# A change to a kernel

A Trainium2 kernel in raw Bass. Each change is traced through the code before it is run; then its result is given, and at the end why.

## The inputs

From the reference program:

~~~python
kernel_name = 'mk_xattn_ffn_d1_seqx_r2_9a7529'
~~~

The reference program's inputs, by name, type and shape:

~~~text
x: float32 [4, 1024, 512]
ctx_1024: float32 [4, 1024, 512]
L0_ffn_weight: float32 [512, 512]
~~~

## The kernel

This version passes the check below.

~~~python
from contextlib import ExitStack
import concourse.bass as bass
from concourse import mybir
ALU = mybir.AluOpType
ACT = mybir.ActivationFunctionType
AX_X = mybir.AxisListType.X
F32 = mybir.dt.float32
F32R = mybir.dt.float32r
BF16 = mybir.dt.bfloat16
P = 128
B, L, D = 4, 1024, 512
NT = L // P
NC = D // P
HD = D // 2
HALF = L // 2
HT = NT // 2
EPS = 1e-5
QPOS, QNEG = 7.0, -8.0
QMIN = 1e-5
ROUND = 1.5 * 2.0**23
CONSTS = 3 * 16
ITEMS = ([(j, P * j, HALF) for j in range(HT - 1)] + [(HT - 1, HALF - P, HALF + P)]
         + [(j, HALF, L) for j in range(HT - 1)] + [(HT - 1, HALF + P, L)] + [(j, P * j, L) for j in range(HT, NT)])
NI = len(ITEMS)
SLOTS = NT + 2
FRONT_A = [[(0, 5), (0, 6)], [(0, 7)], [(0, 9)], [(0, 10)], [(0, 11)], [], [], [],
           [(1, 0)], [(1, 2), (1, 3)]]
FRONT_B = [[], [(0, 8)], [], [], [], [], [], [],
           [(1, 1)], [(1, 4)]]
EARLY = 5
UNITS = [[], [], [0], [1], [2], [3, 4], [5, 6], [7], [], []]
POOL_UNITS = (4, 5)
NU = 2 * NC
AHEAD = 2
CUTS = (5, 3)
STATS_AHEAD = 4
def item_base(k):
    return sum(end - first for _, first, end in ITEMS[:k])
def item_of_tile(j, i):
    return next(k for k, (key, first, end) in enumerate(ITEMS) if key == j and first <= P * i < end)
def has_diagonal(k):
    return ITEMS[k][1] == P * ITEMS[k][0]
def diagonals_before(b, k):
    return NT * b + sum(has_diagonal(i) for i in range(k))
def build(nc, x_in, ctx_in, w_in, ident_in, had_in, mask_in, out):
    with ExitStack() as stack:
        def sb(name, shape, dt=F32):
            return stack.enter_context(nc.sbuf_tensor(name, shape, dt))
        def sem(name):
            return stack.enter_context(nc.semaphore(name))
        def bank(name):
            return stack.enter_context(nc.psum_tensor(name, [P, D], F32))
        ps_item = [bank(f"ps_item{i}") for i in range(2)]
        ps_att = [bank(f"ps_att{i}") for i in range(2)]
        ps_ut = bank("ps_ut")
        ps_had = bank("ps_had")
        ps_qt = stack.enter_context(nc.psum_tensor("ps_qt", [P, 2 * D], BF16))
        ps_ffn = bank("ps_ffn")
        ident = sb("ident", [P, P])
        ident_b = sb("ident_b", [P, P], BF16)
        had = sb("had", [P, P])
        had_r = sb("had_r", [P, 2, 2 * P], F32R)
        mask = sb("mask", [P, P])
        mean_scales = sb("mean_scales", [P, 2])
        minus_half = sb("minus_half", [P, 1])
        round_up = sb("round_up", [P, 1])
        eps = sb("eps", [P, 2])
        ones = sb("ones", [P, P])
        w_raw = sb("w_raw", [P, NC, D])
        w_abs = sb("w_abs", [P, NC])
        w_scale = sb("w_scale", [P, NC])
        w_thr = sb("w_thr", [P, NC])
        w_nthr = sb("w_nthr", [P, NC])
        w_below = sb("w_below", [P, NC, D], BF16)
        w_tern = sb("w_tern", [P, NC, D], BF16)
        w_diag = sb("w_diag", [P, NC, P])
        w_t = sb("w_t", [P, NC, D], BF16)
        w_row = sb("w_row", [P, D])
        kt_raw = sb("kt_raw", [P, NC, L])
        kt_hi = sb("kt_hi", [P, NC, L], F32R)
        kt_lo = sb("kt_lo", [P, NC, L], F32R)
        x_raw = sb("x_raw", [P, NT, D])
        q_hi = sb("q_hi", [P, NT, D], F32R)
        q_lo = sb("q_lo", [P, NT, D], F32R)
        a_hi = sb("a_hi", [P, item_base(NI)], F32R)
        a_lo = sb("a_lo", [P, item_base(NI)], F32R)
        q_full = sb("q_full", [P, 2, D])
        z = sb("z", [P, 4, D])
        u = sb("u", [P, 2, D])
        ut_hi = sb("ut_hi", [P, D], F32R)
        ut_lo = sb("ut_lo", [P, D], F32R)
        junk = sb("junk", [P, D])
        v = sb("v", [P, D])
        q_int = sb("q_int", [P, D], BF16)
        qt = sb("qt", [P, NC, P], BF16)
        y = sb("y", [P, 4, D])
        bn = sb("bn", [P, NT, 6])
        mv = sb("mv", [P, NT, 2])
        var_eps = sb("var_eps", [P, NT])
        rstd = sb("rstd", [P, NT])
        z_sum = sb("z_sum", [P, NT])
        z_mean = sb("z_mean", [P, NT, 2])
        z_sq = sb("z_sq", [P, NT])
        z_sq_eps = sb("z_sq_eps", [P, NT])
        z_rstd = sb("z_rstd", [P, NT])
        h_max = sb("h_max", [P, NT])
        h_top = sb("h_top", [P, NT])
        h_inv = sb("h_inv", [P, NT])
        q_inv = sb("q_inv", [P, NT])
        q_scale = sb("q_scale", [P, NT])
        const_in = sem("const_in")
        weight_in = [sem(f"weight_in{k}") for k in range(NC)]
        kt_in = [sem(f"kt_in{n}") for n in range(NU)]
        x_in_sem = [sem(f"x_in{j}") for j in range(NT)]
        stored = [sem(f"stored{i}") for i in range(4)]
        item_done = sem("item_done")
        att_done = sem("att_done")
        ut_done = sem("ut_done")
        had_done = sem("had_done")
        qt_done = sem("qt_done")
        ffn_done = sem("ffn_done")
        wt_done = sem("wt_done")
        w_row_sum = sem("w_row_sum")
        kt_hi_done = sem("kt_hi_done")
        w_abs_done = sem("w_abs_done")
        w_diag_done = sem("w_diag_done")
        w_row_done = sem("w_row_done")
        wt_copied = sem("wt_copied")
        item_hi = sem("item_hi")
        q_hi_done = sem("q_hi_done")
        sq_done = sem("sq_done")
        ut_hi_done = sem("ut_hi_done")
        v_done = sem("v_done")
        had_r_done = sem("had_r_done")
        ones_done = sem("ones_done")
        ident_b_done = sem("ident_b_done")
        kt_lo_done = [sem(f"kt_lo_done{half}") for half in range(2)]
        masked = sem("masked")
        item_lo = sem("item_lo")
        bn_done = sem("bn_done")
        mv_done = sem("mv_done")
        q_done = sem("q_done")
        z_done = sem("z_done")
        z_mean_done = sem("z_mean_done")
        lower_done = sem("lower_done")
        ut_lo_done = sem("ut_lo_done")
        max_done = sem("max_done")
        top_done = sem("top_done")
        inv_done = sem("inv_done")
        q_inv_done = sem("q_inv_done")
        clipped = sem("clipped")
        qt_copied = sem("qt_copied")
        y_scaled = sem("y_scaled")
        w_scale_done = sem("w_scale_done")
        w_thr_done = sem("w_thr_done")
        w_below_done = sem("w_below_done")
        w_tern_done = sem("w_tern_done")
        pool_const = sem("pool_const")
        var_eps_done = sem("var_eps_done")
        rstd_done = sem("rstd_done")
        q_lo_done = sem("q_lo_done")
        x_sum_done = sem("x_sum_done")
        upper_done = sem("upper_done")
        z_eps_done = sem("z_eps_done")
        z_rstd_done = sem("z_rstd_done")
        y_done = sem("y_done")
        kt_chunks = ctx_in.rearrange("b (c p) t -> p (b c) t", p=P)
        w_rows = w_in.rearrange("(k p) i -> p k i", p=P)
        x_rows = x_in.rearrange("b (j p) d -> p (b j) d", p=P)
        out_rows = out.rearrange("b (j p) d -> p (b j) d", p=P)
        def f32(ap):
            return ap.bitcast(F32)
        def unit(n):
            half, c = divmod(n, NC)
            return c, slice(HALF * half, HALF * half + HALF)
        def item_parts(k):
            _, first, end = ITEMS[k]
            cols = slice(item_base(k), item_base(k + 1))
            return ps_item[k % 2][:, 0:end - first], a_hi[:, cols], a_lo[:, cols]
        wt_banks = [ps_qt[:], ps_had[:].bitcast(BF16)]
        block = stack.enter_context(nc.Block())
        @block.sync
        def _(sp):
            def load_kt(b, n):
                c, rows = unit(n)
                sp.dma_start(kt_raw[:, c:c + 1, rows], kt_chunks[:, bass.ds(NC * b + c, 1), rows]).then_inc(kt_in[n], 16)
            def load_x(b, j):
                sp.dma_start(x_raw[:, j:j + 1, :], x_rows[:, bass.ds(NT * b + j, 1), :]).then_inc(x_in_sem[j], 16)
            def batch(b, last):
                for s in range(SLOTS):
                    if not last and s < 2:
                        sp.wait_ge(kt_lo_done[s], NC * b + NC)
                        for n in range(NC * s, NC * s + NC):
                            load_kt(b + 1, n)
                    if not last and s < NT:
                        sp.wait_ge(z_done, NT * b + s + 1)
                        load_x(b + 1, s)
                    if s >= 3:
                        i = s - 3
                        sp.wait_ge(y_done, NT * b + i + 1)
                        sp.dma_start(out_rows[:, bass.ds(NT * b + i, 1), :], y[:, i % 4:i % 4 + 1, :]).then_inc(
                            stored[i % 4], 16)
                i = NT - 1
                sp.wait_ge(y_done, NT * b + i + 1)
                sp.dma_start(out_rows[:, bass.ds(NT * b + i, 1), :], y[:, i % 4:i % 4 + 1, :]).then_inc(
                    stored[i % 4], 16)
            for n in range(NC):
                load_kt(0, n)
            sp.dma_start(ident[:], ident_in).then_inc(const_in, 16)
            sp.dma_start(had[:], had_in).then_inc(const_in, 16)
            sp.dma_start(mask[:], mask_in).then_inc(const_in, 16)
            load_x(0, 0)
            for k in range(NC):
                sp.dma_start(w_raw[:, k:k + 1, :], w_rows[:, k:k + 1, :]).then_inc(weight_in[k], 16)
            for n in range(NC, NU):
                load_kt(0, n)
            load_x(0, 1)
            for j in range(2, NT):
                load_x(0, j)
            with sp.Fori(0, B - 1) as b:
                batch(b, False)
            batch(B - 1, True)
            for i in range(4):
                sp.wait_ge(stored[i], 16 * B * NT // 4)
        @block.tensor
        def _(pe):
            def item(b, k):
                j, first, end = ITEMS[k]
                ps = ps_item[k % 2]
                at_start = isinstance(b, int) and b == 0
                if not (at_start and k == 0):
                    pe.wait_ge(kt_lo_done[0], NC * b + NC)
                if end > HALF:
                    pe.wait_ge(kt_lo_done[1], NC * b + NC)
                if not (at_start and k < 2):
                    pe.wait_ge(item_lo, NI * b + k - 1)
                n = end - first
                steps = [(c, l, r) for l, r in ((kt_hi, kt_hi), (kt_hi, kt_lo), (kt_lo, kt_hi)) for c in range(NC)]
                for n_step, (c, l, r) in enumerate(steps):
                    if at_start and k == 0 and n_step < NC:
                        pe.wait_ge(kt_hi_done, c + 1)
                    elif at_start and k == 0 and n_step < 2 * NC:
                        pe.wait_ge(kt_lo_done[0], c + 1)
                    last = nc.tensor.matmul(ps[:, 0:n], l[:, c, P * j:P * j + P], r[:, c, first:end],
                                            start=(n_step == 0), stop=(n_step == len(steps) - 1))
                last.then_inc(item_done, 1)
            def attention(b, i, steps):
                if steps[0] == 0:
                    pe.wait_ge(item_lo, NI * b + max(item_of_tile(j, i) for j in range(i + 1)) + 1)
                    pe.wait_ge(q_lo_done, NT * b + i + 1)
                    pe.wait_ge(q_hi_done, NT * b + i + 1)
                for n in range(*steps):
                    j = n // 3
                    k = item_of_tile(j, i)
                    at = item_base(k) + P * i - ITEMS[k][1]
                    l, r = ((a_hi, q_hi), (a_hi, q_lo), (a_lo, q_hi))[n % 3]
                    last = nc.tensor.matmul(ps_att[i % 2][:], l[:, at:at + P], r[:, j, :],
                                            start=(n == 0), stop=(n == 3 * i + 2))
                if n == 3 * i + 2:
                    last.then_inc(att_done, 1)
            def transpose_u(b, i):
                pe.wait_ge(upper_done, NT * b + i + 1)
                pe.wait_ge(lower_done, NT * b + i + 1)
                for c in range(NC):
                    last = nc.tensor.transpose(ps_ut[:, P * c:P * c + P], u[:, i % 2, P * c:P * c + P], ident[:])
                last.then_inc(ut_done, 1)
            def hadamard(b, i):
                pe.wait_ge(ut_lo_done, NT * b + i + 1)
                for half in range(2):
                    out_cols = slice(2 * P * half, 2 * P * half + 2 * P)
                    for c in range(2):
                        cols = slice(P * (2 * half + c), P * (2 * half + c) + P)
                        nc.tensor.matmul(ps_had[:, out_cols], ut_hi[:, cols], had_r[:, c, :], start=(c == 0), stop=False)
                        last = nc.tensor.matmul(ps_had[:, out_cols], ut_lo[:, cols], had_r[:, c, :], start=False,
                                                stop=(c == 1))
                last.then_inc(had_done, 1)
            def transpose_q(b, i):
                pe.wait_ge(clipped, NT * b + i + 1)
                for c in range(NC):
                    last = nc.tensor.transpose(ps_qt[:, P * c:P * c + P], q_int[:, P * c:P * c + P], ident_b[:])
                last.then_inc(qt_done, 1)
            def ffn(b, i):
                pe.wait_ge(qt_copied, NT * b + i + 1)
                pe.wait_ge(y_scaled, NT * b + i)
                for c in range(NC):
                    last = nc.tensor.matmul(ps_ffn[:], qt[:, c, :], w_t[:, c, :], start=(c == 0), stop=(c == NC - 1))
                last.then_inc(ffn_done, 1)
            def front(b, items, last):
                for off, k in items:
                    if not (last and off):
                        item(b + off, k)
            def batch(b, last):
                for s in range(SLOTS):
                    total = 3 * (s + 1)
                    cuts = (total - sum(CUTS), total - CUTS[1], total) if 2 <= s < NT else (total, total, total)
                    if s == 0:
                        attention(b, s, (0, total))
                    front(b, FRONT_A[s], last)
                    if 0 < s < NT:
                        attention(b, s, (0, cuts[0]))
                    if 1 <= s <= NT:
                        transpose_u(b, s - 1)
                    if 2 <= s < NT:
                        attention(b, s, (cuts[0], cuts[1]))
                    if s >= 2:
                        transpose_q(b, s - 2)
                    if 2 <= s < NT:
                        attention(b, s, (cuts[1], cuts[2]))
                    front(b, FRONT_B[s], last)
                    if 1 <= s <= NT:
                        hadamard(b, s - 1)
                    if s >= 2:
                        ffn(b, s - 2)
            for k in range(4):
                item(0, k)
            for k in range(4, EARLY):
                item(0, k)
            pe.wait_ge(const_in, CONSTS)
            pe.wait_ge(ident_b_done, 1)
            pe.wait_ge(w_tern_done, NC)
            for c in range(NC):
                for k in range(NC):
                    last = nc.tensor.transpose(wt_banks[c // 2][:, D * (c % 2) + P * k:D * (c % 2) + P * k + P],
                                               w_tern[:, k, P * c:P * c + P], ident_b[:])
                if c % 2:
                    last.then_inc(wt_done, 1)
            pe.wait_ge(w_diag_done, NC)
            pe.wait_ge(ones_done, 1)
            for k in range(NC):
                last = nc.tensor.matmul(ps_ffn[:, P * k:P * k + P], ones[:], w_diag[:, k, :], start=True, stop=True)
            last.then_inc(w_row_sum, 1)
            pe.wait_ge(had_r_done, 4)
            with pe.Fori(0, B - 1) as b:
                batch(b, False)
            batch(B - 1, True)
        @block.scalar
        def _(act):
            def split_kt(b, n):
                c, rows = unit(n)
                if not (isinstance(b, int) and b == 0):
                    act.wait_ge(item_done, NI * (b - 1) + (NI if n >= NC else NI - HT))
                act.wait_ge(kt_in[n], 16 * b + 16)
                nc.scalar.copy(kt_hi[:, c, rows], kt_raw[:, c, rows]).then_inc(kt_hi_done, 1)
            def item(b, k):
                ps, hi, _ = item_parts(k)
                if has_diagonal(k):
                    act.wait_ge(masked, diagonals_before(b, k) + 1)
                else:
                    act.wait_ge(item_done, NI * b + k + 1)
                nc.scalar.copy(hi, ps).then_inc(item_hi, 1)
            def values_hi(b, i):
                act.wait_ge(q_done, NT * b + i + 1)
                nc.scalar.copy(q_hi[:, i, :], q_full[:, i % 2, :]).then_inc(q_hi_done, 1)
            def square(b, i):
                act.wait_ge(z_mean_done, NT * b + i + 1)
                nc.scalar.activation(junk[:], z[:, i % 4, :], ACT.Square, bias=z_mean[:, i, 0:1],
                                     accum_out=z_sq[:, i:i + 1]).then_inc(sq_done, 1)
            def split_u(b, i):
                act.wait_ge(ut_done, NT * b + i + 1)
                nc.scalar.copy(ut_hi[:], ps_ut[:]).then_inc(ut_hi_done, 1)
            def quantise(b, i):
                act.wait_ge(q_inv_done, NT * b + i + 1)
                nc.scalar.activation(v[:], ps_had[:], ACT.Identity, bias=round_up[:],
                                     scale=q_inv[:, i:i + 1]).then_inc(v_done, 1)
            def front(b, items, last):
                for off, k in items:
                    if not (last and off):
                        item(b + off, k)
            def batch(b, last):
                for s in range(SLOTS):
                    if 1 <= s <= NT:
                        square(b, s - 1)
                    if s >= 2:
                        quantise(b, s - 2)
                    front(b, FRONT_A[s], last)
                    if 1 <= s <= NT:
                        split_u(b, s - 1)
                    if not last:
                        for n in UNITS[s]:
                            split_kt(b + 1, n)
                    if s + AHEAD < NT:
                        values_hi(b, s + AHEAD)
                    if s >= NT and not last:
                        values_hi(b + 1, s - NT)
                    front(b, FRONT_B[s], last)
            for n in range(NC):
                split_kt(0, n)
            act.wait_ge(const_in, CONSTS)
            for at, sign in ((had_r[:, 0, 0:P], 1.0), (had_r[:, 0, P:2 * P], 1.0), (had_r[:, 1, 0:P], 1.0),
                             (had_r[:, 1, P:2 * P], -1.0)):
                nc.scalar.activation(at, had[:], ACT.Copy, scale=sign).then_inc(had_r_done, 1)
            for k in range(NC):
                act.wait_ge(weight_in[k], 16)
                nc.scalar.activation(w_below[:, k, :], w_raw[:, k, :], ACT.Abs, accum_out=w_abs[:, k:k + 1]).then_inc(w_abs_done, 1)
            item(0, 0)
            for n in range(NC, NU):
                split_kt(0, n)
            item(0, 1)
            values_hi(0, 0)
            item(0, 2)
            act.wait_ge(w_scale_done, NC)
            for k in range(NC):
                nc.scalar.mul(w_diag[:, k, :], ident[:], w_scale[:, k:k + 1]).then_inc(w_diag_done, 1)
            item(0, 3)
            item(0, 4)
            values_hi(0, 1)
            for half in range(2):
                act.wait_ge(wt_done, half + 1)
                nc.scalar.copy(w_t[:, 2 * half:2 * half + 2, :].rearrange("p c o -> p (c o)"), wt_banks[half]).then_inc(wt_copied, 1)
            act.wait_ge(w_row_sum, 1)
            nc.scalar.copy(w_row[:], ps_ffn[:]).then_inc(w_row_done, 1)
            act.wait_ge(pool_const, 4)
            with act.Fori(0, B - 1) as b:
                batch(b, False)
            batch(B - 1, True)
        @block.vector
        def _(dve):
            def split_kt(b, n):
                c, rows = unit(n)
                dve.wait_ge(kt_hi_done, NU * b + n + 1)
                nc.vector.tensor_tensor(kt_lo[:, c, rows], kt_raw[:, c, rows], f32(kt_hi[:, c, rows]),
                                        ALU.subtract).then_inc(kt_lo_done[n // NC], 1)
            def mask_item(b, k):
                if has_diagonal(k):
                    ps = item_parts(k)[0]
                    dve.wait_ge(item_done, NI * b + k + 1)
                    nc.vector.tensor_tensor(ps[:, 0:P], ps[:, 0:P], mask[:], ALU.mult).then_inc(masked, 1)
            def split_item(b, k):
                ps, hi, lo = item_parts(k)
                dve.wait_ge(item_hi, NI * b + k + 1)
                nc.vector.tensor_tensor(lo, ps, f32(hi), ALU.subtract).then_inc(item_lo, 1)
            def item(b, k):
                mask_item(b, k)
                split_item(b, k)
            def statistics(b, i):
                dve.wait_ge(x_in_sem[i], 16 * b + 16)
                nc.vector.bn_stats(bn[:, i, :], x_raw[:, i, :])
            def mean_variance(i):
                nc.vector.bn_aggr(mv[:, i, :], bn[:, i, :]).then_inc(mv_done, 1)
            def values(b, i):
                dve.wait_ge(rstd_done, NT * b + i + 1)
                if not (isinstance(b, int) and b == 0 and i < 2):
                    dve.wait_ge(x_sum_done, NT * b + i - 1)
                nc.vector.tensor_scalar(q_full[:, i % 2, :], x_raw[:, i, :], mv[:, i, 0:1], rstd[:, i:i + 1],
                                        ALU.subtract, ALU.mult).then_inc(q_done, 1)
            def residual(b, i):
                dve.wait_ge(att_done, NT * b + i + 1)
                dve.wait_ge(x_sum_done, NT * b + i + 1)
                nc.vector.scalar_tensor_tensor(out=z[:, i % 4, :], in0=ps_att[i % 2][:], scalar=1.0, in1=x_raw[:, i, :],
                                               op0=ALU.mult, op1=ALU.add,
                                               accum_out=z_sum[:, i:i + 1]).then_inc(z_done, 1)
            def means(b, i):
                dve.wait_ge(z_done, NT * b + i + 1)
                nc.vector.tensor_scalar(z_mean[:, i, :], mean_scales[:], z_sum[:, i:i + 1], None,
                                        ALU.mult).then_inc(z_mean_done, 1)
            def lower_half(b, i):
                dve.wait_ge(z_mean_done, NT * b + i + 1)
                nc.vector.scalar_tensor_tensor(out=u[:, i % 2, 0:HD], in0=z[:, i % 4, 0:HD],
                                               scalar=z_mean[:, i, 1:2], in1=z[:, i % 4, HD:D],
                                               op0=ALU.subtract, op1=ALU.add).then_inc(lower_done, 1)
            def split_u(b, i):
                dve.wait_ge(ut_hi_done, NT * b + i + 1)
                nc.vector.tensor_tensor(ut_lo[:], ps_ut[:], f32(ut_hi[:]), ALU.subtract).then_inc(ut_lo_done, 1)
            def row_scale(b, i):
                at = slice(i, i + 1)
                dve.wait_ge(had_done, NT * b + i + 1)
                nc.vector.tensor_reduce(h_max[:, at], ps_had[:], AX_X, ALU.max,
                                        apply_absolute_value=True).then_inc(max_done, 1)
                dve.wait_ge(max_done, NT * b + i + 1)
                dve.wait_ge(z_rstd_done, NT * b + i + 1)
                nc.vector.tensor_scalar(h_top[:, at], h_max[:, at], z_rstd[:, at], QMIN, ALU.mult,
                                        ALU.max).then_inc(top_done, 1)
                dve.wait_ge(top_done, NT * b + i + 1)
                nc.vector.reciprocal(h_inv[:, at], h_top[:, at]).then_inc(inv_done, 1)
                nc.vector.tensor_scalar(q_scale[:, at], h_top[:, at], 1.0 / QPOS, None, ALU.mult)
                dve.wait_ge(inv_done, NT * b + i + 1)
                nc.vector.tensor_scalar(q_inv[:, at], h_inv[:, at], z_rstd[:, at], QPOS, ALU.mult,
                                        ALU.mult).then_inc(q_inv_done, 1)
            def clip(b, i):
                dve.wait_ge(v_done, NT * b + i + 1)
                nc.vector.tensor_scalar(q_int[:], v[:], ROUND, QPOS, ALU.subtract, ALU.min).then_inc(clipped, 1)
            def copy_qt(b, i):
                dve.wait_ge(qt_done, NT * b + i + 1)
                nc.vector.tensor_scalar(qt[:], ps_qt[:, 0:D].rearrange("p (c t) -> p c t", c=NC), QNEG, None,
                                        ALU.max).then_inc(qt_copied, 1)
            def scale_ffn(b, i):
                dve.wait_ge(ffn_done, NT * b + i + 1)
                dve.wait_ge(stored[i % 4], 16 * (2 * b + i // 4))
                nc.vector.scalar_tensor_tensor(out=y[:, i % 4, :], in0=ps_ffn[:], scalar=q_scale[:, i:i + 1],
                                               in1=w_row[:], op0=ALU.mult, op1=ALU.mult).then_inc(y_scaled, 1)
            def front(b, items, last):
                for off, k in items:
                    if not (last and off):
                        item(b + off, k)
            late_item = FRONT_B[NT][0][1]
            def batch(b, last):
                for s in range(SLOTS):
                    i = s + STATS_AHEAD
                    if s == 0:
                        residual(b, s)
                        statistics(b, i)
                        means(b, s)
                        values(b, s + AHEAD)
                        lower_half(b, s)
                    if s >= 2:
                        row_scale(b, s - 2)
                    if s == SLOTS - 1 and not last:
                        split_item(b + 1, late_item)
                    units = [n for n in UNITS[s - 1] if n not in POOL_UNITS] if s and not last else []
                    items = [(b + off, k) for off, k in FRONT_A[s] if not (last and off)]
                    if s < NT:
                        for item_of in items:
                            mask_item(*item_of)
                    for n in units:
                        split_kt(b + 1, n)
                    if s == SLOTS - 1 and items:
                        mask_item(*items[0])
                    if s >= 2:
                        clip(b, s - 2)
                    if s == NT and items:
                        mask_item(*items[0])
                    if HT <= s < SLOTS - 1:
                        scale_ffn(b, s - 3)
                    for n_item, item_of in enumerate(items):
                        if s == SLOTS - 1 and n_item:
                            mask_item(*item_of)
                        split_item(*item_of)
                    if s == SLOTS - 1:
                        scale_ffn(b, s - 3)
                    if s == 1:
                        residual(b, s)
                        means(b, s)
                    if 1 <= s <= NT:
                        split_u(b, s - 1)
                    if s >= 2:
                        copy_qt(b, s - 2)
                    if s == 3:
                        scale_ffn(b, s - 3)
                    if 0 < s and i < NT:
                        statistics(b, i)
                    elif 0 < s < NT and not last:
                        statistics(b + 1, i - NT)
                    if 2 <= s < NT:
                        residual(b, s)
                        means(b, s)
                    if 0 < s and s + AHEAD < NT:
                        values(b, s + AHEAD)
                    if s >= NT and not last:
                        values(b + 1, s - NT)
                    if 0 < s < NT:
                        lower_half(b, s)
                    if s == NT and not last:
                        mask_item(b + 1, late_item)
                    else:
                        front(b, FRONT_B[s], last)
                    if i < NT or (s < NT and not last):
                        mean_variance(i % NT)
                scale_ffn(b, NT - 1)
            nc.vector.memset(mean_scales[:, 0:1], -1.0 / D)
            nc.vector.memset(mean_scales[:, 1:2], 2.0 / D)
            nc.vector.memset(ones[:], 1.0).then_inc(ones_done, 1)
            for n in range(NC):
                split_kt(0, n)
            dve.wait_ge(const_in, CONSTS)
            nc.vector.tensor_copy(ident_b[:], ident[:]).then_inc(ident_b_done, 1)
            def first_statistics(i):
                dve.wait_ge(x_in_sem[i], 16)
                nc.vector.bn_stats(bn[:, i, :], x_raw[:, i, :]).then_inc(bn_done, 1)
                dve.wait_ge(bn_done, i + 1)
                mean_variance(i)
            def below(k):
                at = slice(k, k + 1)
                dve.wait_ge(w_abs_done, k + 1)
                nc.vector.tensor_scalar(w_scale[:, at], w_abs[:, at], 1.0 / D, QMIN, ALU.mult, ALU.max).then_inc(w_scale_done, 1)
                dve.wait_ge(w_scale_done, k + 1)
                nc.vector.tensor_scalar(w_nthr[:, at], w_scale[:, at], -0.5, None, ALU.mult).then_inc(w_thr_done, 1)
                nc.vector.tensor_scalar(w_thr[:, at], w_scale[:, at], 0.5, None, ALU.mult).then_inc(w_thr_done, 1)
                dve.wait_ge(w_thr_done, 2 * k + 2)
                nc.vector.tensor_scalar(w_below[:, k, :], w_raw[:, k, :], w_nthr[:, at], None, ALU.is_lt).then_inc(w_below_done, 1)
            def ternary(k):
                dve.wait_ge(w_below_done, k + 1)
                nc.vector.scalar_tensor_tensor(out=w_tern[:, k, :], in0=w_raw[:, k, :], scalar=w_thr[:, k:k + 1],
                                               in1=w_below[:, k, :], op0=ALU.is_gt, op1=ALU.subtract).then_inc(w_tern_done, 1)
            first_statistics(0)
            below(0)
            values(0, 0)
            ternary(0)
            below(1)
            mask_item(0, 0)
            ternary(1)
            split_item(0, 0)
            below(2)
            mask_item(0, 1)
            for n in range(NC, NU):
                if n not in POOL_UNITS:
                    split_kt(0, n)
            split_item(0, 1)
            ternary(2)
            item(0, 2)
            below(3)
            ternary(3)
            item(0, 3)
            first_statistics(1)
            item(0, 4)
            values(0, 1)
            first_statistics(2)
            first_statistics(3)
            with dve.Fori(0, B - 1) as b:
                batch(b, False)
            batch(B - 1, True)
        @block.gpsimd
        def _(pool):
            def norm(b, i):
                at = slice(i, i + 1)
                pool.wait_ge(mv_done, NT * b + i + 1)
                nc.gpsimd.tensor_tensor(var_eps[:, at], mv[:, i, 1:2], eps[:, 0:1], ALU.add).then_inc(var_eps_done, 1)
                pool.wait_ge(var_eps_done, NT * b + i + 1)
                nc.gpsimd.tensor_tensor(rstd[:, at], var_eps[:, at], minus_half[:], ALU.pow).then_inc(rstd_done, 1)
            def values_lo(b, i):
                pool.wait_ge(q_hi_done, NT * b + i + 1)
                nc.gpsimd.tensor_tensor(q_lo[:, i, :], q_full[:, i % 2, :], f32(q_hi[:, i, :]),
                                        ALU.subtract).then_inc(q_lo_done, 1)
            def split_kt(b, n):
                c, rows = unit(n)
                pool.wait_ge(kt_hi_done, NU * b + n + 1)
                nc.gpsimd.tensor_tensor(kt_lo[:, c, rows], kt_raw[:, c, rows], f32(kt_hi[:, c, rows]),
                                        ALU.subtract).then_inc(kt_lo_done[n // NC], 1)
            def x_sum(b, i):
                pool.wait_ge(q_done, NT * b + i + 1)
                nc.gpsimd.tensor_tensor(x_raw[:, i, :], x_raw[:, i, :], q_full[:, i % 2, :], ALU.add).then_inc(x_sum_done, 1)
            def upper_half(b, i):
                pool.wait_ge(z_done, NT * b + i + 1)
                nc.gpsimd.tensor_tensor(u[:, i % 2, HD:D], z[:, i % 4, 0:HD], z[:, i % 4, HD:D],
                                        ALU.subtract).then_inc(upper_done, 1)
            def norm_z(b, i):
                at = slice(i, i + 1)
                pool.wait_ge(sq_done, NT * b + i + 1)
                nc.gpsimd.tensor_tensor(z_sq_eps[:, at], z_sq[:, at], eps[:, 1:2], ALU.add).then_inc(z_eps_done, 1)
                pool.wait_ge(z_eps_done, NT * b + i + 1)
                nc.gpsimd.tensor_tensor(z_rstd[:, at], z_sq_eps[:, at], minus_half[:], ALU.pow).then_inc(z_rstd_done, 1)
            def add_z(b, i):
                pool.wait_ge(y_scaled, NT * b + i + 1)
                nc.gpsimd.tensor_tensor(y[:, i % 4, :], y[:, i % 4, :], z[:, i % 4, :], ALU.add).then_inc(y_done, 1)
            def batch(b, last):
                for s in range(SLOTS):
                    if s + AHEAD < NT:
                        norm(b, s + AHEAD)
                    if s >= NT and not last:
                        norm(b + 1, s - NT)
                    if s + 1 < NT:
                        values_lo(b, s + 1)
                        x_sum(b, s + 1)
                    if s == SLOTS - 1 and not last:
                        values_lo(b + 1, 0)
                        x_sum(b + 1, 0)
                    if s and not last:
                        for n in UNITS[s - 1]:
                            if n in POOL_UNITS:
                                split_kt(b + 1, n)
                    if s >= 3:
                        add_z(b, s - 3)
                    if s < NT:
                        upper_half(b, s)
                        norm_z(b, s)
                add_z(b, NT - 1)
            nc.gpsimd.memset(minus_half[:], -0.5).then_inc(pool_const, 1)
            nc.gpsimd.memset(round_up[:], ROUND).then_inc(pool_const, 1)
            nc.gpsimd.memset(eps[:, 0:1], EPS).then_inc(pool_const, 1)
            nc.gpsimd.memset(eps[:, 1:2], D * EPS).then_inc(pool_const, 1)
            pool.wait_ge(pool_const, 4)
            norm(0, 0)
            for n in POOL_UNITS:
                split_kt(0, n)
            values_lo(0, 0)
            x_sum(0, 0)
            norm(0, 1)
            with pool.Fori(0, B - 1) as b:
                batch(b, False)
            batch(B - 1, True)
def kernel(x, ctx_1024, L0_ffn_weight):
    import numpy as np
    import concourse.bacc as bacc
    from concourse import mybir as mb
    from concourse.bass_utils import run_bass_kernel_spmd
    had = np.ones((1, 1), np.float32)
    while had.shape[0] < P:
        had = np.block([[had, had], [had, -had]])
    arrays = {
        "x_dram": np.ascontiguousarray(x),
        "ctx_dram": np.ascontiguousarray(np.transpose(ctx_1024, (0, 2, 1))),
        "weight_dram": np.ascontiguousarray(L0_ffn_weight),
        "ident_dram": np.eye(P, dtype=np.float32),
        "had_dram": np.ascontiguousarray(had, dtype=np.float32),
        "mask_dram": np.triu(np.ones((P, P), np.float32)),
    }
    nc = bacc.Bacc("TRN2", target_bir_lowering=False, num_devices=1)
    args = [nc.dram_tensor(n, a.shape, mb.dt.from_np(a.dtype), kind="ExternalInput").ap() for n, a in arrays.items()]
    out = nc.dram_tensor("out_dram", (B, L, D), mb.dt.float32, kind="ExternalOutput").ap()
    build(nc, *args, out)
    r = run_bass_kernel_spmd(nc, [arrays], core_ids=[0])
    return r.results[0]["out_dram"]
~~~

## The check

Each version is built for the chip and then run in the instruction-level simulator with its race detector on. The run must end, and the outputs must be finite and agree with the reference within bounds. A version can fail by a data race, a semaphore race, a deadlock, NaN or inf, wrong values, a read of memory that it has not written, or a refusal by the build. The simulator fills memory that was never written with NaN and refuses most reads of bytes that still belong to an earlier tile.

## Change 1, to the kernel above

~~~diff
--- before.py
+++ after.py
@@ -151,6 +151,7 @@
         clipped = sem("clipped")
         qt_copied = sem("qt_copied")
         y_scaled = sem("y_scaled")
+        last_y_done = sem("last_y_done")
         w_scale_done = sem("w_scale_done")
         w_thr_done = sem("w_thr_done")
         w_below_done = sem("w_below_done")
@@ -201,7 +202,10 @@
                         sp.dma_start(out_rows[:, bass.ds(NT * b + i, 1), :], y[:, i % 4:i % 4 + 1, :]).then_inc(
                             stored[i % 4], 16)
                 i = NT - 1
-                sp.wait_ge(y_done, NT * b + i + 1)
+                if last:
+                    sp.wait_ge(last_y_done, 1)
+                else:
+                    sp.wait_ge(y_done, NT * b + i + 1)
                 sp.dma_start(out_rows[:, bass.ds(NT * b + i, 1), :], y[:, i % 4:i % 4 + 1, :]).then_inc(
                     stored[i % 4], 16)
             for n in range(NC):
@@ -300,6 +304,8 @@
                         attention(b, s, (0, cuts[0]))
                     if 1 <= s <= NT:
                         transpose_u(b, s - 1)
+                    if s == NT and last:
+                        hadamard(b, s - 1)
                     if 2 <= s < NT:
                         attention(b, s, (cuts[0], cuts[1]))
                     if s >= 2:
@@ -307,7 +313,7 @@
                     if 2 <= s < NT:
                         attention(b, s, (cuts[1], cuts[2]))
                     front(b, FRONT_B[s], last)
-                    if 1 <= s <= NT:
+                    if 1 <= s < NT or (s == NT and not last):
                         hadamard(b, s - 1)
                     if s >= 2:
                         ffn(b, s - 2)
@@ -370,10 +376,12 @@
                 for s in range(SLOTS):
                     if 1 <= s <= NT:
                         square(b, s - 1)
+                    if s == NT and last:
+                        split_u(b, s - 1)
                     if s >= 2:
                         quantise(b, s - 2)
                     front(b, FRONT_A[s], last)
-                    if 1 <= s <= NT:
+                    if 1 <= s < NT or (s == NT and not last):
                         split_u(b, s - 1)
                     if not last:
                         for n in UNITS[s]:
@@ -515,6 +523,8 @@
                         split_kt(b + 1, n)
                     if s == SLOTS - 1 and items:
                         mask_item(*items[0])
+                    if s == NT and last:
+                        split_u(b, s - 1)
                     if s >= 2:
                         clip(b, s - 2)
                     if s == NT and items:
@@ -530,7 +540,7 @@
                     if s == 1:
                         residual(b, s)
                         means(b, s)
-                    if 1 <= s <= NT:
+                    if 1 <= s < NT or (s == NT and not last):
                         split_u(b, s - 1)
                     if s >= 2:
                         copy_qt(b, s - 2)
@@ -556,6 +566,10 @@
                     if i < NT or (s < NT and not last):
                         mean_variance(i % NT)
                 scale_ffn(b, NT - 1)
+                if last:
+                    i = NT - 1
+                    dve.wait_ge(y_scaled, NT * b + i + 1)
+                    nc.vector.tensor_tensor(y[:, i % 4, :], y[:, i % 4, :], z[:, i % 4, :], ALU.add).then_inc(last_y_done, 1)
             nc.vector.memset(mean_scales[:, 0:1], -1.0 / D)
             nc.vector.memset(mean_scales[:, 1:2], 2.0 / D)
             nc.vector.memset(ones[:], 1.0).then_inc(ones_done, 1)
@@ -662,7 +676,8 @@
                     if s < NT:
                         upper_half(b, s)
                         norm_z(b, s)
-                add_z(b, NT - 1)
+                if not last:
+                    add_z(b, NT - 1)
             nc.gpsimd.memset(minus_half[:], -0.5).then_inc(pool_const, 1)
             nc.gpsimd.memset(round_up[:], ROUND).then_inc(pool_const, 1)
             nc.gpsimd.memset(eps[:, 0:1], EPS).then_inc(pool_const, 1)
~~~

### Trace

1. The hunks, in order.
 - A semaphore `last_y_done` is added.
 - `sp`, end of `batch`: in the last batch the final store waits on `last_y_done` >= 1 instead of `y_done`.
 - `pe`, s == 8, last batch: `hadamard(b, 7)` moves to just after `transpose_u(b, 7)`, ahead of `transpose_q(b, 6)`. This touches `ps_had`, `ut_hi`, `ut_lo`, `had_done`.
 - `act`, s == 8, last batch: `split_u(b, 7)` moves ahead of `quantise(b, 6)`. This touches `ps_ut`, `ut_hi`, `ut_hi_done`.
 - `dve`, s == 8, last batch: `split_u(b, 7)` moves ahead of `clip(b, 6)`. This touches `ps_ut`, `ut_lo`, `ut_lo_done`.
 - `dve`, end of the last batch: an add of `z` into `y` slot 3 is added, incrementing `last_y_done`.
 - `pool`: `add_z(b, 7)` is dropped in the last batch.

2. Final add and store. The last batch has b = 3, so NT*b + i + 1 = 32 for i = 7. `scale_ffn(3, 7)` writes `y[:, 3, :]` and raises `y_scaled` to 32. The new code has `dve.wait_ge(y_scaled, NT * b + i + 1)`, so the same-engine read of `y` waits for the write to complete. `z[:, 3, :]` comes from `residual(3, 7)`, and `means(3, 7)` had already waited for `z_done` 32 on this queue. All operands are SBUF F32 starting at partition 0, which VectorE accepts. This access is ordered.

3. Does anything still expect `y_done` 32? `sp` at s = 9 waits for i = 6, value 31. Pool at s = 9 runs `add_z(3, 6)`, which raises it to 31. The store of tile 7 waits for `last_y_done` 1, which has one increment in the whole program. `stored[3]` still receives 8 stores, total 128, matching `16 * B * NT // 4`. No count is missing.

4. Is there a cycle at s = 8 in the last batch? PE's `transpose_u(3, 7)` needs `upper_done` and `lower_done` at 32, both from s = 7. ACT runs `square(7)`, then `split_u(7)` on `ut_done` 32. DVE runs `row_scale(6)` first, needing `had_done` 31 (PE, end of s = 7) and `z_rstd_done` 31, then `split_u(7)` on `ut_hi_done` 32. PE's `hadamard(7)` takes `ut_lo_done` 32. ACT then runs `quantise(6)` on `q_inv_done` 31, DVE `clip(6)` on `v_done` 31, and PE `transpose_q(6)` on `clipped` 31. Every wait is met by something earlier on another queue, so no cycle forms.

5. `ut_hi` and `ut_lo` as single buffers. ACT overwrites `ut_hi` for tile 7 after `ut_done` 32, which comes from a transpose issued after `hadamard(6)`. The Trainium skill's TensorE page states that matmuls start and complete in program order, so `hadamard(6)` has finished reading. DVE overwrites `ut_lo` after `row_scale(6)` waited for `had_done` 31. Both hold.

6. `ps_ut` before `transpose_u(3, 7)` writes it. The readers for tile 6 are ACT `split_u(6)` and DVE `split_u(6)`, both at s = 7 in the old positions. DVE's read comes after ACT's through `ut_hi_done` 31, and PE's `hadamard(6)` waited for `ut_lo_done` 31 before this transpose. That pair is closed.

7. `ps_had`. Can `hadamard(3, 7)` write the bank before tile 6 has been read out? Two readers must be done: `row_scale(6)` on DVE with `tensor_reduce(h_max[:, at], ps_had[:], ...)`, and `quantise(6)` on ACT with `nc.scalar.activation(v[:], ps_had[:], ACT.Identity, ...)`.
 The DVE reader: `row_scale(6)` waits on `max_done` 31 itself, and `split_u(7)` follows it on the same queue before it increments `ut_lo_done`. That reader is ordered.

8. The ACT reader. In the earlier batches, and in the version before the change, ACT runs `quantise(s - 2)` before `split_u(s - 1)`, and DVE runs `clip(s - 2)`, with `dve.wait_ge(v_done, NT * b + i + 1)`, before its own `split_u(s - 1)`. Thus `ut_lo_done` 32 implied `v_done` 31. PE also ran `transpose_q(6)`, waiting on `clipped` 31, before `hadamard(7)`.
 All of these links are removed at s = 8 with b = 3. ACT now issues `split_u(7)`, then `quantise(6)`. DVE issues `split_u(7)`, then `clip(6)`. PE issues `hadamard(7)`, then `transpose_q(6)`.

9. Is another path left? `hadamard(7)` has one wait, `pe.wait_ge(ut_lo_done, NT * b + i + 1)`, value 32. Its producer is DVE `split_u(7)`, which waited for `ut_hi_done` 32, made by ACT before `quantise(6)` was issued. PE's earlier waits at s = 8 are `upper_done` and `lower_done` at 32, set from pool and DVE work at s = 7, where the latest consumed `v_done` is 30 (`clip(5)`). None names `v_done` 31 or `clipped` 31. Nothing orders PE's write of `ps_had` for tile 7 after ACT's read for tile 6.

10. Timing. `quantise(6)` may start once `q_inv_done` 31 is there and ACT is past its `split_u(7)`. From that same point DVE may run its `split_u(7)` and release `hadamard(7)`. The ACT read and the PE write can therefore overlap in one bank, all quadrants. The PSUM page says the hardware does not arbitrate such accesses and raises a collision. If PE wins outright, tile 6 is quantised from tile 7's data.

11. Remaining neighbours. `v[:]` written by `quantise(6)`: its reader `clip(5)` precedes `row_scale(6)` on DVE, and `transpose_q(5)` on PE had consumed `clipped` 30; `q_inv_done` 31 follows. `ps_qt` and `ps_ffn` keep their waits. At s = 9 `quantise(7)` reads `ps_had` after `row_scale(7)`, with no later Hadamard write. These places are sound.

12. Weighing. The store and add rework is ordered, and no deadlock appears. The single fault is the unordered pair on `ps_had`, met once, at s = 8 of the last batch: PE `hadamard(3, 7)` writing against ACT `quantise(3, 6)` reading. The missing order holds on every schedule, while wrong values depend on which side wins. The forecast is that the race detector reports a data race there.

Verdict before the run: it fails with a data race (chance of passing: 4 in 100).

### Result

The version failed with a data race.

~~~text
PsumBankConflict: PSUM bank conflict (core 0): PE WRITE(ps_had) and the earlier Activation READ(ps_had) both use PSUM bank 5, partitions 0-31, and nothing orders them: the earlier instruction is Activation instruction #222 and engine PE is only synchronized with Activation instructions through #221.
Prior Instruction I-1721 : ACT Activation wait:S[q_inv_done]>=31 out=[dt.float32@v_set:[[512, 128], [1, 512]]] in=[dt.float32@ps_had_set:[[512, 128], [1, 512]], dt.float32@round_up_set:[[1, 128], [1, 1]], dt.float32@q_inv_set+6:[[8, 128], [1, 1]], 0] func=ActivationFunctionType.Identity  update:S[v_done]++1
Current Instruction I-1396 :  PE Matmult wait:S[ut_lo_done]>=32 out=[dt.float32@ps_had_set:[[512, 128], [1, 256]]] in=[dt.float32r@had_r_set:[[512, 128], [1, 256]], dt.float32r@ut_hi_set:[[512, 128], [1, 128]]] start_tensor_calc=True stop_tensor_calc=False tile_size=(128, 128) tile_position=(0, 0) 
~~~

## Trying a fix

Step 9 found this fault: the printed PE write waits only for `ut_lo_done` 32, while the earlier Activation read of `ps_had` (`q_inv_done` 31) is `quantise(3, 6)`, instruction #222. PE must wait for that read's own signal, `v_done` 31, at the moved `hadamard(b, s - 1)` call.

~~~diff
--- before.py
+++ after.py
@@ -306,4 +306,5 @@
                         transpose_u(b, s - 1)
                     if s == NT and last:
+                        pe.wait_ge(v_done, NT * b + s - 1)
                         hadamard(b, s - 1)
                     if 2 <= s < NT:
~~~

With b = 3 and s = 8 the wait is for 31, the increment of `quantise(3, 6)`. That needs `q_inv_done` 31 from `row_scale(6)`, which does not depend on `hadamard(7)`, so no cycle forms. The increment to 32 follows on the same ACT queue. A reuse of `q_int` exposed by the move is guarded: `copy_qt(6)` waits for `qt_done` 31 before `clip(7)`. A second hidden race remains the main, small risk. Chance of passing: 95 in 100.

The patched version passed the check.

The run confirms that the wait for `v_done` 31 closes the race in the simulator; the patched version was not run on a chip. It cures the fault with no more order than that pair needs. What it takes away is the overlap of `hadamard(3, 7)` with `quantise(3, 6)`, which was the fault itself. The Hadamard step still stands ahead of `transpose_q(3, 6)`, and both early `split_u` calls and the final add on DVE stay.

## Why change 1 failed

The deciding rule, from the PSUM page of the Trainium skill and from the message, is that accesses by two engines to one bank and quadrant must be ordered.

Before the change three chains ordered the ACT read ahead of the PE write: `quantise` ahead of `split_u` on ACT, `clip` ahead of `split_u` on DVE, and `transpose_q` ahead of `hadamard` on PE.

A chip would be exposed too: an overlap raises `PSUM_COLLISION` with wrong data, and a late read takes tile 7's values (not run).

The trace in hindsight. Step 9 decided it, and the message confirms it. Recounted: `had_done` 31, `v_done` 31, `clipped` 31 and `stored[3]` at 8 stores, 128, all agree. The patched version keeps the reordered queues and the final add on DVE, so its pass bears out, in the simulator, steps 2 to 6, which closed the store, the deadlock question, `ut_hi`, `ut_lo` and `ps_ut`. Step 10's account of the overlap on the chip, and of the values if PE wins, is not run.

To carry over. When a producer is moved ahead of the previous tile's reader, list which waits and queue orders carried the reader's completion to the next writer of the same buffer, and check that one remains.
